# Retention, cross-attention and mixture-of-experts feed-forward over eight batches

A Trainium2 kernel in raw Bass, and a series of changes to it. Each change is traced through the code, then its result is given.

The kernel runs three stages one after another on `x_all`, which stays in SBUF: `retention`, `cross_attention` and `feed_forward`. Each stage gives every engine its own program, and counting semaphores order all accesses between engines. In cross-attention the tensor engine issues scores and value products and, between them, the items of a plan from `work_of`, which rotate through `W_BANKS` PSUM banks and are counted by `drained`. In the feed-forward stage `turn` transposes a normalised group into the `MISC` banks, `keep_xs` copies it to `xs`, the scalar engine and GpSimd split it into a rounded part and a rest, and `gate_up`, `silu`, `multiply` and `down` work on two alternating buffers. The first two groups are turned, copied and split by straight code ahead of the loops over `NG`.

## The inputs

The reference program's inputs, by name, type and shape:

~~~text
x: float32 [8, 512, 256]
ctx_1024: float32 [8, 1601, 256]
L0_attn_past_kv: float32 [16, 16, 16]
L0_attn_W_qkv: float32 [256, 768]
L0_attn_gn_weight: float32 [16]
L0_attn_gn_bias: float32 [16]
L0_xattn_Wq: float32 [256, 256]
L0_xattn_bq: float32 [256]
L0_xattn_Wk: float32 [256, 256]
L0_xattn_bk: float32 [256]
L0_xattn_Wv: float32 [256, 256]
L0_xattn_bv: float32 [256]
L0_xattn_Wo: float32 [256, 256]
L0_xattn_bo: float32 [256]
L0_ffn_gate_w: float32 [8, 256]
L0_ffn_lb_bias: float32 [8]
L0_ffn_expert_gate_w: float32 [8, 128, 256]
L0_ffn_expert_up_w: float32 [8, 128, 256]
L0_ffn_expert_down_w: float32 [8, 256, 128]
L0_ffn_shared_gate_w: float32 [256, 256]
L0_ffn_shared_up_w: float32 [256, 256]
L0_ffn_shared_down_w: float32 [256, 256]
~~~

## The kernel

This version passes the check below. Parts that the changes do not touch are left out, as marked.

~~~python
from contextlib import ExitStack
import numpy as np
import concourse.bass as bass
from concourse import mybir
F32 = mybir.dt.float32
BF16 = mybir.dt.bfloat16
F32R = mybir.dt.float32r
ALU = mybir.AluOpType
ACT = mybir.ActivationFunctionType
AX = mybir.AxisListType
P = 128
B, T, D, H = 8, 512, 256, 16
HD = D // H
TT = T // P
KT = D // P
HT = P // HD
NT = B * TT
S = 1601
SC = -(-S // P)
EPS = 1e-5
def widths(total, step):
    return [min(step, total - i) for i in range(0, total, step)]
R_BANKS = 6
SPLIT_PASSES = ((1, 0), (0, 1), (0, 0))
Y_BANKS = (7, 6)
R_ITEMS = 36
R_LINKS = 19
def retention(nc, x_all, ln2, io):
    with ExitStack() as ctx:
        def sb(name, shape, dt=F32):
            return ctx.enter_context(nc.sbuf_tensor(name, shape, dt))
        def sem(name):
            return ctx.enter_context(nc.semaphore(name))
        ps = ctx.enter_context(nc.psum_tensor("r_ps", [P, 8, 512], F32))
# ... lines 35 to 85 left out
        NCONST = 10
        block = ctx.enter_context(nc.Block())
        @block.sync
        def _(sp):
            sp.dma_start(x_all[:, 0:TT, :], io["x"][0].rearrange("(n p) d -> p n d", p=P)).then_inc(x_loaded, 16)
            sp.dma_start(ident[:], io["ident"]).then_inc(ident_loaded, 16)
            sp.dma_start(wqkv[:], io["wqkv"].rearrange("(k p) n -> p k n", p=P)).then_inc(rw_loaded, 16)
# ... lines 93 to 101 left out
        def _(pe):
            def v_of(c, f):
                return vz[:, c, f * HT // 2:(f + 1) * HT // 2, 0:4:3, :]
# ... lines 105 to 114 left out
            def stats(b):
                pe.wait_ge(stats_ready, b + 1)
                pe.matmul(ps[:, R_BANKS, 0:2], meanw[:], rs2[:], start=True, stop=True).then_inc(stats_filled, 1)
# ... lines 118 to 130 left out
            def batch(b, last=False):
# ... lines 132 to 134 left out
                def bank():
                    if not (first and KT + k[0] < R_BANKS):
                        pe.wait_ge(drained, start + (k[0] - R_BANKS + 1))
                    k[0] += 1
                    return (KT + k[0] - 1) % R_BANKS
                pe.wait_ge(drained, start if first else start - 1)
                for part in range(2):
                    if part and not first:
# ... lines 143 to 165 left out
                def states(c):
                    for f in range(KT):
                        o = bank()
                        pe.matmul(ps[:, o, 0:P], kd[:, c, f * P:(f + 1) * P],
                                  v_of(c, f), start=True, stop=True).then_inc(filled, 1)
# ... lines 171 to 216 left out
        @block.scalar
        def _(act):
            def root(n):
                act.wait_ge(var_ready, n)
                nc.scalar.activation(std[:], var[:], ACT.Sqrt).then_inc(std_ready, 1)
            def widen(b, f):
                act.wait_ge(drained, KT + b * R_ITEMS + (f + 1))
                for h in range(HT):
                    ins = nc.scalar.activation(qwide[:, f, h, :], qT[:, f, :], ACT.Copy, scale=headmask[:, h:h + 1])
                    ins.then_inc(q_wide, 1)
            act.wait_ge(rw_loaded, 16)
            nc.scalar.activation(w_parts[0][:], wqkv[:], ACT.Copy).then_inc(rw_rounded, 1)
            root(1)
            act.wait_ge(consts, 16 * NCONST)
            widen(0, 0)
            widen(0, 1)
# ... lines 233 to 246 left out
        def _(pool):
# ... lines 248 to 257 left out
            def group_norm(b):
                pool.wait_ge(affine_ready, b + 1)
                nc.gpsimd.tensor_tensor(pool_carrier[:], ga[:], gbm[:], ALU.add)
                for f in range(KT):
                    nc.gpsimd.tensor_scalar(y[:, f, :], rT[:, f, :], ga[:, f:f + 1], gbm[:, f:f + 1],
                                            ALU.mult, ALU.add).then_inc(y_ready, 1)
            decay_q(0)
            with pool.Fori(1, B) as b:
# ... lines 266 to 269 left out
        def _(dve):
            steps = [0]
            base = [0]
            def link(ins):
                steps[0] += 1
                ins.then_inc(link_r, 1)
                dve.wait_ge(link_r, base[0] + steps[0])
            def carry_wait():
                nc.vector.memset(carrier[:], 0.0)
            def row_moments(b):
# ... lines 280 to 285 left out
                link(ins)
                nc.vector.tensor_scalar(var[:], lmv[:, :, 1], EPS, None, ALU.add).then_inc(var_ready, 1)
            def normalise_moments(b):
                dve.wait_ge(x_loaded, b * 16 + 16)
                row_moments(b)
            def normalise(b, n):
                dve.wait_ge(std_ready, n)
                link(nc.vector.reciprocal(rstd[:], std[:]))
                for t in range(TT):
                    ins = nc.vector.tensor_scalar(xn[:, t, :], x_all[:, bass.ds(b * TT + t, 1), :].rearrange("p o d -> p (o d)"),
                                                  lmv[:, t, 0:1], rstd[:, t:t + 1], ALU.subtract, ALU.mult)
                ins.then_inc(xn_ready, 1)
            def second_moments(b):
                for half in range(2):
                    dve.wait_ge(y_filled, b * 2 + (half + 1))
                    xb = x_all[:, bass.ds(b * TT + 2 * half, 2), :]
                    nc.vector.tensor_tensor(xb, xb, ps[:, Y_BANKS[half], :].rearrange("p (t d) -> p t d", t=2),
                                            ALU.add).then_inc(x1_ready, 1)
                dve.wait_ge(x1_ready, b * 2 + 2)
                carry_wait()
                row_moments(b)
            def keep_second(b, n):
                out = ln2[:, bass.ts(b, TT), :]
                nc.vector.tensor_copy(out[:, :, 0], lmv[:, :, 0])
                dve.wait_ge(std_ready, n)
                link(nc.vector.reciprocal(out[:, :, 1], std[:]))
            def batch_moments(items):
# ... lines 313 to 316 left out
                nc.vector.scalar_tensor_tensor(out=rs2[:, 1:2], in0=rmv[:, 0:1], scalar=rmv[:, 0:1],
                                               in1=rmv[:, 1:2], op0=ALU.mult, op1=ALU.add).then_inc(stats_ready, 1)
            def batch_variance(b):
                dve.wait_ge(stats_filled, b + 1)
                link(nc.vector.tensor_copy(gs2[:], ps[:, R_BANKS, 0:2]))
                link(nc.vector.tensor_scalar(rmv[:, 0:1], gs2[:, 0:1], gs2[:, 0:1], None, ALU.mult))
                link(nc.vector.tensor_scalar(rmv[:, 1:2], gs2[:, 1:2], rmv[:, 0:1], EPS, ALU.subtract, ALU.add))
                nc.vector.tensor_copy(var[:], rmv[:, 1:2].broadcast_to([P, TT])).then_inc(var_ready, 1)
            def batch_affine(n):
                dve.wait_ge(std_ready, n)
                link(nc.vector.reciprocal(rstd[:], std[:]))
                link(nc.vector.tensor_scalar(ga[:], gw[:], rstd[:, 0:1], None, ALU.mult))
                link(nc.vector.tensor_scalar(gbm[:], ga[:], gs2[:, 0:1], None, ALU.mult))
                nc.vector.tensor_tensor(gbm[:], gb[:], gbm[:], ALU.subtract).then_inc(affine_ready, 1)
            def keep_xnT(f, o):
                link(nc.vector.tensor_copy(xnT[0][:, f, :], ps[:, o, :]))
                nc.vector.tensor_tensor(xnT[1][:, f, :], ps[:, o, :], xnT[0][:, f, :],
                                        ALU.subtract).then_inc(drained, 1)
            def batch(b, roots, first=False, last=False):
                k = [0]
                start = KT + b * R_ITEMS
                def item():
                    dve.wait_ge(filled, start + (k[0] + 1))
                    k[0] += 1
                    return (KT + k[0] - 1) % R_BANKS
# ... lines 342 to 362 left out
                def states(c):
                    for f in range(KT):
# ... lines 365 to 368 left out
                        else:
                            link(nc.vector.tensor_tensor(stmp[:], ps[:, o, 0:P], blockmask[:], ALU.mult))
                            nc.vector.scalar_tensor_tensor(out=state[:, c + 1, f, :], in0=state[:, c, f, :],
                                                           scalar=chunkdecay[:, f:f + 1], in1=stmp[:],
                                                           op0=ALU.mult, op1=ALU.add).then_inc(drained, 1)
                            dve.wait_ge(drained, start + k[0])
                def output(c):
                    o = item()
                    nc.vector.tensor_copy(rT[:, :, c * P:(c + 1) * P],
                                          ps[:, o, 0:D].rearrange("p (f t) -> p f t", f=KT))
                    nc.vector.bn_stats(rbst[:, c, :], ps[:, o, 0:D]).then_inc(drained, 1)
                scores(0)
                scores(1)
# ... lines 382 to 430 left out
G = 4
GH = H // G
KPARTS = [0, 1, 0, 2, 0, 1]
QPARTS = [0, 0, 1, 0, 2, 1]
NB = len(KPARTS)
XR = NB * HD
MR = 3
FULL = S // 512
TAIL = S - FULL * 512
W_BANKS = 3
COLS = [(i * 512, w) for i, w in enumerate(widths(S, 512))]
V_RUNS = [(0, 2), (2, 2), (4, 2), (6, 2), (8, 2), (10, 1), (11, 1), (12, 1)]
SPLITS = KT + KT * len(COLS)
K_CHUNKS = (1, 3, 6, 8)
V_CHUNKS = ((1, 11), (1, 12), (2, 11), (2, 12), (3, 1), (3, 4), (3, 7), (3, 11))
def next_group_items(g):
    out = []
    for j in range(GH):
        out += [("max", g, j, t, i) for t in range(TT) for i in range(FULL)] + [("tails", g, j)]
    return out
def projection_items():
    q = [("xnT", f) for f in range(KT)] + [("q", f) for f in range(KT)]
    k = [("k", f, i) for f in range(KT) for i in range(len(COLS))]
    v = [("v", i) for i in range(len(V_RUNS))]
    return q, k, v
def work_of(prev, following):
    plan = [[[] for _ in range(SC)] for _ in range(G)]
    q, k, v = projection_items()
    if prev:
        plan[0][1].append(("norm", G - 1))
        plan[0][3] += [("oT", 0), ("oT", 1)]
        plan[0][5].append(("wo", 0))
        plan[0][6].append(("wo", 1))
    if following:
        plan[0][7] += q[0:2]
        late_q = [(0, 11), (0, 12)]
        for n, item in enumerate(k):
            plan[1 + n // len(COLS)][K_CHUNKS[n % len(COLS)]].append(item)
        for item, (g, c) in zip(q[2:4] + v, late_q + list(V_CHUNKS)):
            if c != SC - 2:
                plan[g][c].append(item)
    for g in range(1, G):
        plan[g][1].append(("norm", g - 1))
    for g in range(G):
        if g < G - 1 or following:
            todo = next_group_items((g + 1) % G)
            for c in range(SC - 2):
                m = 5 if c < 8 else 4
                plan[g][c] += todo[:m]
                todo = todo[m:]
            assert not todo
            plan[g][SC - 2].append(("shift", (g + 1) % G))
    if following:
        for item, (g, c) in zip(q[2:4] + v, late_q + list(V_CHUNKS)):
            if c == SC - 2:
                plan[g][c].append(item)
    return plan
def order(plan):
    return [item for group in plan for chunk in group for item in chunk]
def prologue_items():
    q, k, v = projection_items()
    return q + k + v + next_group_items(0) + [("shift", 0)]
N_PRO = len(prologue_items())
N_FIRST = len(order(work_of(False, True)))
N_MID = len(order(work_of(True, True)))
PREV = N_MID - N_FIRST
X_LINKS = 22
S_ITEMS = 2 * SC * G
def cross_attention(nc, x_all, ln2, io):
    assert N_MID % W_BANKS == 0
    with ExitStack() as ctx:
        def sb(name, shape, dt=F32):
            return ctx.enter_context(nc.sbuf_tensor(name, shape, dt))
        def sem(name):
            return ctx.enter_context(nc.semaphore(name))
        ps = ctx.enter_context(nc.psum_tensor("x_ps", [P, 8, 512], F32))
        PV, WORK = 4, 5
# ... lines 508 to 533 left out
        k_dram = nc.dram_tensor("k_parts", [B, KT, 3, P, S], BF16, kind="Internal").ap()
        q_dram = nc.dram_tensor("q_parts", [B, KT, 3, P, T], BF16, kind="Internal").ap()
# ... lines 536 to 546 left out
        NCONST = 9
        KQ = 16 * 2 * NB
        plans = {"first": work_of(False, True), "mid": work_of(True, True), "last": work_of(True, False)}
        def start_of(b):
            return N_PRO if isinstance(b, int) and b == 0 else b * N_MID + N_PRO - PREV
        def bank_of(b, n):
            return WORK + ((N_PRO if isinstance(b, int) and b == 0 else N_PRO - PREV) + n) % W_BANKS
        def position(kind, item):
            return order(plans[kind]).index(item)
# ... lines 556 to 565 left out
        def _(sp):
# ... lines 567 to 570 left out
            def load_ctx(b):
                sp.dma_start(ctxT[:], io["ctxT"][b].rearrange("(k p) c -> p k c", p=P)).then_inc(ctx_loaded, 16)
            def spill_q(b):
                sp.wait_ge(split_done, b * SPLITS + KT)
                sp.dma_start(q_dram[b].rearrange("k j p t -> p (k j) t"),
                             qp[:].rearrange("p k j t -> p (k j) t")).then_inc(q_spilled, 16)
            def spill_k(b, f):
                sp.wait_ge(split_done, b * SPLITS + KT + (f + 1) * len(COLS))
                sp.dma_start(k_dram[b, f].rearrange("j p t -> p j t"), kp[:, f]).then_inc(k_spilled[f], 16)
# ... lines 580 to 590 left out
            def attended(b, g):
                sp.wait_ge(s_filled, b * S_ITEMS + (g + 1) * 2 * SC)
            def load_shift(b, g, done):
                sp.wait_ge(drained, done)
                for j in range(GH):
                    sp.dma_start(qst[g][XR:XR + MR, j, :], mrows[j * MR:(j + 1) * MR, :]).then_inc(m_loaded, 16)
# ... lines 597 to 599 left out
            spill_q(0)
            for f in range(KT):
                spill_k(0, f)
                load_group(0, 2 * f)
                load_group(0, 2 * f + 1)
            load_shift(0, 0, N_PRO)
            def batch(b, kind):
                start = start_of(b)
                if kind != "last":
                    if kind == "first":
                        sp.wait_ge(drained, N_PRO)
                    else:
                        sp.wait_ge(drained, start)
                    load_ctx(b + 1)
                if kind != "first":
                    attended(b - 1, G - 1)
                    load_group(b, G - 1)
                for g in range(G):
                    if kind != "last":
                        if g == 1:
                            spill_q(b + 1)
                            spill_k(b + 1, 0)
                        if g >= 1:
                            if g > 1:
                                attended(b, g - 1)
                            load_group(b + 1, g - 1)
                        if g == 2:
                            spill_k(b + 1, 1)
                    if g < G - 1 or kind != "last":
                        load_shift(b, (g + 1) % G, start + (position(kind, ("shift", (g + 1) % G)) + 1))
# ... lines 630 to 634 left out
        def _(pe):
# ... lines 636 to 700 left out
            def batch(b, kind):
                start = start_of(b)
                plan = plans[kind]
                k = [0]
                def values(g, q):
                    if q == 0:
                        if not (kind == "first" and g == 0):
                            pe.wait_ge(pv_evac, b * G + g)
                        pe.wait_ge(v_ready, b * 2 * G + 2 * (g + 1))
                    pe.wait_ge(exp_done, b * S_ITEMS + (g * 2 * SC + 2 * (q + 1)))
                    w = min(P, S - q * P)
                    for j in range(GH):
                        slot = (g * 2 * SC + 2 * q + j // 2) % 4
                        m = pe.matmul(ps[32 * j:32 * j + HD + 1, PV, :], vst[g][0:w, q, j, :],
                                      probs[0:w, slot, j % 2, :], start=q == 0, stop=q == SC - 1)
                    m.then_inc(pv_used, 1)
                def fill(g, items):
                    for item in items:
                        nxt = (g + 1) % G
                        if item == ("max", nxt, 0, 0, 0):
                            pe.wait_ge(kq_loaded[nxt], (b + (g == G - 1)) * KQ + KQ)
                        if item[0] == "shift":
                            pe.wait_ge(mparts_ready, b * G + (g + 2))
                        if item[0] == "norm":
                            pe.wait_ge(pv_evac, b * G + g)
                        pe.wait_ge(drained, start + (k[0] - W_BANKS + 1))
                        work(item, bank_of(b, k[0]), b, b + 1, lambda i: start + (position(kind, i) + 1))
                        k[0] += 1
                for g in range(G):
                    pe.wait_ge(m_loaded, b * 16 * GH * G + 16 * GH * (g + 1))
                    for c in range(SC):
                        w = min(P, S - c * P)
                        for pair in range(2):
                            n = g * 2 * SC + 2 * c + pair
                            if not (kind == "first" and n < 2):
                                pe.wait_ge(exp_done, b * S_ITEMS + (n - 1))
                            for h in range(2):
                                m = pe.matmul(ps[0:w, 2 * (n % 2) + h, :], kst[g][:, 2 * pair + h, c * P:c * P + w],
                                              qst[g][:, 2 * pair + h, :], start=True, stop=True)
                            m.then_inc(s_filled, 1)
                            if c != SC - 2:
                                fill(g, plan[g][c][0:2] if pair == 0 else plan[g][c][2:3])
                        if c:
                            values(g, c - 1)
                        fill(g, plan[g][c] if c == SC - 2 else plan[g][c][3:])
                    values(g, SC - 1)
            batch(0, "first")
            with pe.Fori(1, B - 1) as b:
                batch(b, "mid")
            batch(B - 1, "last")
            n = start_of(B - 1) + len(order(plans["last"]))
            end = [("norm", G - 1), ("oT", 0), ("oT", 1), ("wo", 0), ("wo", 1)]
            pe.wait_ge(pv_evac, B * G)
            for i, item in enumerate(end):
                pe.wait_ge(drained, n + i - W_BANKS + 1)
                work(item, WORK + (n + i) % W_BANKS, B - 1, B, lambda it: n + end.index(it) + 1)
        @block.scalar
        def _(act):
            def batch(b, kind):
                for g in range(G):
                    for c in range(SC):
                        w = min(P, S - c * P)
                        for pair in range(2):
                            n = g * 2 * SC + 2 * c + pair
                            act.wait_ge(s_filled, b * S_ITEMS + (n + 1))
                            if not (kind == "first" and n // 2 < 2):
                                act.wait_ge(pv_used, b * (S_ITEMS // 2) + (n // 2 - 1))
                            nc.scalar.activation(probs[0:w, n % 4, :, :], ps[0:w, 2 * (n % 2):2 * (n % 2) + 2, :],
                                                 ACT.Exp, scale=HD ** -0.5).then_inc(exp_done, 1)
# ... lines 770 to 773 left out
        def _(pool):
# ... lines 775 to 785 left out
            def place_v(g):
                for rows, lo, hi in ((P, 0, SC - 1), (S - (SC - 1) * P, SC - 1, SC)):
                    cols = slice(g * GH * HD, (g + 1) * GH * HD)
                    nc.gpsimd.tensor_tensor(
                        vst[g][0:rows, lo:hi, :, 0:HD],
                        v_all[0:rows, lo:hi, cols].rearrange("p c (j d) -> p c j d", d=HD),
                        bv[0:rows, cols].rearrange("p (j d) -> p j d", d=HD).unsqueeze(1).broadcast_to(
                            [rows, hi - lo, GH, HD]), ALU.add).then_inc(v_ready, 1)
            pool.wait_ge(ones_set, 6)
            at0 = lambda i: prologue_items().index(i) + 1
# ... lines 796 to 798 left out
            def batch(b, kind):
                start = start_of(b)
                at = lambda i: start + (position(kind, i) + 1)
                if kind != "first":
                    pool.wait_ge(pv_used, b * (S_ITEMS // 2))
                    place_v(G - 1)
                if kind != "last":
                    splits(b + 1, at)
                    pool.wait_ge(drained, at(("v", len(V_RUNS) - 1)))
                    for g in range(G - 1):
                        pool.wait_ge(pv_used, b * (S_ITEMS // 2) + SC * (g + 1))
                        place_v(g)
            batch(0, "first")
# ... lines 812 to 817 left out
            def link(ins):
                steps[0] += 1
                ins.then_inc(link_x, 1)
                dve.wait_ge(link_x, base[0] + steps[0])
            def normalise(b):
                for t in range(TT):
                    row = bass.ds(b * TT + t, 1)
                    ins = nc.vector.tensor_scalar(
                        xn[:, t, :], x_all[:, row, :].rearrange("p o d -> p (o d)"),
                        ln2[:, row, 0:1].rearrange("p o d -> p (o d)"), ln2[:, row, 1:2].rearrange("p o d -> p (o d)"),
                        ALU.subtract, ALU.mult)
                ins.then_inc(xn_ready, 1)
            def first_part(o, dst, bias, n, b1, w):
                nc.vector.tensor_scalar(dst, o[:, 0:w], bias, None, ALU.add)
                if not (isinstance(b1, int) and b1 == 0 and n < 2):
                    dve.wait_ge(split_done, b1 * SPLITS + (n - 1))
                return nc.vector.tensor_scalar(rest[:, n % 2, 0:w], o[:, 0:w], bias, None, ALU.add)
# ... lines 835 to 907 left out
            def evacuate(groups):
                dve.wait_ge(pv_used, groups)
                return nc.vector.tensor_copy(ou[:], ps[:, PV, :]).then_inc(pv_evac, 1)
            def batch(b, kind):
                start = start_of(b)
                plan = plans[kind]
                k = 0
                for g in range(G):
                    if not (kind == "first" and g == 0):
                        evacuate(b * (S_ITEMS // 2) + g * SC)
                    for c in range(SC):
                        if g == 0 and c == 5 and kind != "last":
                            normalise(b + 1)
                        for item in plan[g][c]:
                            work(item, bank_of(b, k), b, b + 1, start + (k + 1), b * G + (g + 1))
                            k += 1
# ... lines 924 to 936 left out
E = 8
TOPK = 2
SH = 2
HID = E + SH
NG = NT // TT
UNCHOSEN = -1e30
LEAD = 2
SHARED = SH * NG
def feed_forward(nc, x_all, io, out):
    with ExitStack() as ctx:
        def sb(name, shape, dt=F32):
            return ctx.enter_context(nc.sbuf_tensor(name, shape, dt))
        def sem(name):
            return ctx.enter_context(nc.semaphore(name))
        def parts(name, shape):
            return [sb(name + part, shape, F32R) for part in ("_rounded", "_rest")]
        ps = ctx.enter_context(nc.psum_tensor("f_ps", [P, 8, 512], F32))
        GATE, UP, DOWN, MISC = 0, 2, 4, 6
# ... lines 955 to 986 left out
        consts, stored, link_f = sem("f_consts"), sem("f_stored"), sem("f_link")
        var_ready, std_ready, xn_ready = sem("f_var"), sem("f_std_ready"), sem("f_xn_ready")
        turned, xs_drained, xnT_rounded, xnT_split = sem("turned"), sem("xs_drained"), sem("xnT_rounded"), sem("xnT_split")
        logits_filled, logits_drained = sem("logits_filled"), sem("logits_drained")
        logits_ready, score_ready, sums_ready, off_ready = (sem("logits_ready"), sem("score_ready"),
                                                            sem("sums_ready"), sem("off_ready"))
        sums_filled, off_filled, off_turned = sem("sums_filled"), sem("off_filled"), sem("off_turned")
        ws_loaded, w_loaded, w_rounded, w_split = sem("ws_loaded"), sem("w_loaded"), sem("w_rounded"), sem("w_split")
        wd_scaled = sem("wd_scaled")
        gate_filled, up_filled, silu_done, hid_done = (sem("gate_filled"), sem("up_filled"), sem("silu_done"),
                                                       sem("hid_done"))
        hid_rounded, hid_split, hid_used = sem("hid_rounded"), sem("hid_split"), sem("hid_used")
        down_filled, down_drained = sem("down_filled"), sem("down_drained")
        NCONST = 6
        ROOTS = (slice(0, TT), slice(TT, NT))
        S_SPLITS = 3
        def shared_parts(part):
            return (wg[part][:, :, E * P:], wu[part][:, :, E * P:], wd[part][:, E:, :])
        def routed(w):
            return w[:, :, 0:E * P]
        block = ctx.enter_context(nc.Block())
        @block.sync
        def _(sp):
            sp.dma_start(ident[:], io["ident"]).then_inc(consts, 16)
            for n, name in enumerate(("wg", "wu")):
                sp.dma_start(raw_s[:, n], io[name][:, E * P:].rearrange("(k p) n -> p k n", p=P)).then_inc(ws_loaded, 16)
            sp.dma_start(raw_s[:, 2], io["wd"][E * P:].rearrange("(k p) n -> p k n", p=P)).then_inc(ws_loaded, 16)
# ... lines 1014 to 1021 left out
            with sp.Fori(0, NG) as n:
                sp.wait_ge(down_drained, (NG + n) * 2 + 2)
                sp.dma_start(out[n].rearrange("(t p) d -> p t d", p=P), x_all[:, bass.ts(n, TT), :]).then_inc(stored, 16)
            sp.wait_ge(stored, 16 * NG)
        @block.tensor
        def _(pe):
            def product(out_, lhs, rhs, last=True):
# ... lines 1029 to 1032 left out
                return m
            def turn(n, first=False):
                pe.wait_ge(xn_ready, n + 1)
                if not first:
                    pe.wait_ge(logits_drained, n)
                for f in range(KT):
                    for t in range(TT):
                        m = pe.transpose(ps[:, MISC + f, t * P:(t + 1) * P], xn[:, t, f * P:(f + 1) * P], ident[:])
                    m.then_inc(turned, 1)
            def to_logits(n):
                pe.wait_ge(xs_drained, n * KT + KT)
                for t in range(TT):
                    for kk in range(KT):
                        m = pe.matmul(ps[:, MISC, t * E:(t + 1) * E], xs[:, kk, t * P:(t + 1) * P],
                                      gate_w[:, kk, :], start=kk == 0, stop=kk == KT - 1)
                m.then_inc(logits_filled, 1)
            def gate_up(n, j, number, buf, first=False):
                cols = bass.ts(n, T)
                if not first:
                    pe.wait_ge(silu_done, number - 1)
                m = product(ps[:, GATE + buf, :], lambda part, kk: wg[part][:, kk, j * P:(j + 1) * P],
                            lambda part, kk: xnT[part][:, kk, cols], j >= E)
                if j < E:
                    if j == 0:
                        pe.wait_ge(off_turned, n + 1)
                    m = pe.matmul(ps[:, GATE + buf, :], pickb[:, j * P:(j + 1) * P], offT[:], start=False, stop=True)
                m.then_inc(gate_filled, 1)
                if not first:
                    pe.wait_ge(hid_done, number - 1)
                product(ps[:, UP + buf, :], lambda part, kk: wu[part][:, kk, j * P:(j + 1) * P],
                        lambda part, kk: xnT[part][:, kk, cols]).then_inc(up_filled, 1)
            def down(j, number, buf, start, stop, group, first=False):
                pe.wait_ge(hid_split, number + 1)
                for t in range(TT):
                    if start and not first and t % 2 == 0:
                        pe.wait_ge(down_drained, group * 2 - 2 + (t // 2 + 1))
                    for n, (l, r) in enumerate(SPLIT_PASSES):
                        m = pe.matmul(ps[:, DOWN + t // 2, (t % 2) * D:(t % 2 + 1) * D],
                                      hid[l][:, buf, t * P:(t + 1) * P], wd[r][:, j, :],
                                      start=start and n == 0 and t % 2 == 0,
                                      stop=stop and n == len(SPLIT_PASSES) - 1 and t % 2 == 1, skip_group_check=True)
                    if stop and t == 1:
                        m.then_inc(down_filled, 1)
                m.then_inc(hid_used, 1)
            pe.wait_ge(consts, 16 * NCONST)
            turn(0, True)
            to_logits(0)
            pe.wait_ge(w_split, S_SPLITS)
            pe.wait_ge(xnT_split, KT)
            gate_up(0, E, 0, 0, True)
            turn(1)
            gate_up(0, E + 1, 1, 1, True)
            to_logits(1)
            down(E, 0, 0, True, False, 0, True)
            with pe.Fori(2, NG) as n:
                turn(n)
                pe.wait_ge(xnT_split, n * KT)
                gate_up(n - 1, E, n * SH - 2, 0)
                down(E + 1, n * SH - 3, 1, False, True, n - 2)
                to_logits(n)
                gate_up(n - 1, E + 1, n * SH - 1, 1)
                down(E, n * SH - 2, 0, True, False, n - 1)
            pe.wait_ge(xnT_split, NG * KT)
            gate_up(NG - 1, E, SHARED - 2, 0)
            down(E + 1, SHARED - 3, 1, False, True, NG - 2)
# ... lines 1098 to 1127 left out
        def _(act):
            def silu(number, buf, first=False):
                act.wait_ge(gate_filled, number + 1)
                if not first:
                    act.wait_ge(hid_done, number - 1)
                nc.scalar.activation(act_g[:, buf, :], ps[:, GATE + buf, :], ACT.Silu).then_inc(silu_done, 1)
            def round_hid(number, buf, first=False):
                act.wait_ge(hid_done, number + 1)
                if not first:
                    act.wait_ge(hid_used, number - 1)
                nc.scalar.activation(hid[0][:, buf, :], hid_whole[:, buf, :], ACT.Copy).then_inc(hid_rounded, 1)
            def round_xnT(n):
                for f in range(KT):
                    act.wait_ge(xs_drained, n * KT + (f + 1))
                    nc.scalar.activation(xnT[0][:, f, bass.ts(n, T)], xs[:, f, :], ACT.Copy).then_inc(xnT_rounded, 1)
            act.wait_ge(ws_loaded, 16 * S_SPLITS)
            for n, w in enumerate(shared_parts(0)):
                nc.scalar.activation(w, raw_s[:, n], ACT.Copy).then_inc(w_rounded, 1)
            for n, tiles in enumerate(ROOTS):
                act.wait_ge(var_ready, n + 1)
                nc.scalar.activation(std[:, tiles], mv[:, tiles, 1], ACT.Sqrt).then_inc(std_ready, 1)
                if n == 0:
                    round_xnT(0)
            for n, w in enumerate((wg, wu)):
                act.wait_ge(w_loaded, 16 * (n + 1))
                nc.scalar.activation(routed(w[0]), raw[:], ACT.Copy).then_inc(w_rounded, 1)
                if n == 0:
                    silu(0, 0, True)
                    round_hid(0, 0, True)
                    round_xnT(1)
                    silu(1, 1, True)
                    round_hid(1, 1, True)
            with act.Fori(2, NG) as n:
                round_xnT(n)
                for s in range(SH):
                    silu(n * SH - SH + s, s)
                    round_hid(n * SH - SH + s, s)
            act.wait_ge(logits_ready, 1)
            nc.scalar.activation(score[:], logits[:], ACT.Sigmoid).then_inc(score_ready, 1)
            for s in range(SH):
                silu(SHARED - SH + s, s)
                round_hid(SHARED - SH + s, s)
            for e in range(LEAD):
                silu(SHARED + e, e % 2)
            act.wait_ge(wd_scaled, 1)
            nc.scalar.activation(wd[0][:, 0:E, :], raw_d, ACT.Copy).then_inc(w_rounded, 1)
            round_hid(SHARED, 0)
            for e in range(LEAD, E):
                silu(SHARED + e, e % 2)
                round_hid(SHARED + e - 1, (e - 1) % 2)
            with act.Fori(1, NG) as n:
                for e in range(E):
                    silu(SHARED + n * E + e, e % 2)
                    round_hid(SHARED + n * E + e - 1, (e - 1) % 2)
            round_hid(SHARED + NG * E - 1, 1)
        @block.gpsimd
        def _(pool):
            def rest_xnT(n):
                for f in range(KT):
                    pool.wait_ge(xnT_rounded, n * KT + (f + 1))
                    cols = bass.ts(n, T)
                    nc.gpsimd.tensor_tensor(xnT[1][:, f, cols], xs[:, f, :], xnT[0][:, f, cols],
                                            ALU.subtract).then_inc(xnT_split, 1)
            def rest_hid(number, buf):
                pool.wait_ge(hid_rounded, number + 1)
                nc.gpsimd.tensor_tensor(hid[1][:, buf, :], hid_whole[:, buf, :], hid[0][:, buf, :],
                                        ALU.subtract).then_inc(hid_split, 1)
            for n, (rounded, rest) in enumerate(zip(shared_parts(0), shared_parts(1))):
                pool.wait_ge(w_rounded, n + 1)
                nc.gpsimd.tensor_tensor(rest, raw_s[:, n], rounded, ALU.subtract).then_inc(w_split, 1)
            rest_xnT(0)
            for n, w in enumerate((wg, wu)):
                pool.wait_ge(w_rounded, S_SPLITS + n + 1)
                nc.gpsimd.tensor_tensor(routed(w[1]), raw[:], routed(w[0]), ALU.subtract).then_inc(w_split, 1)
                if n == 0:
                    rest_hid(0, 0)
                    rest_xnT(1)
                    rest_hid(1, 1)
            with pool.Fori(2, NG) as n:
                rest_xnT(n)
                for s in range(SH):
                    rest_hid(n * SH - SH + s, s)
            for s in range(SH):
                rest_hid(SHARED - SH + s, s)
            pool.wait_ge(w_rounded, S_SPLITS + 3)
            nc.gpsimd.tensor_tensor(wd[1][:, 0:E, :], raw_d, wd[0][:, 0:E, :], ALU.subtract).then_inc(w_split, 1)
            with pool.Fori(0, NG) as n:
                for e in range(E):
                    rest_hid(SHARED + n * E + e, e % 2)
        @block.vector
        def _(dve):
            steps = [0]
            def link(ins):
                steps[0] += 1
                ins.then_inc(link_f, 1)
                dve.wait_ge(link_f, steps[0])
            def normalise(n):
                for t in range(TT):
                    row = bass.ds(n * TT + t, 1)
                    ins = nc.vector.tensor_scalar(
                        xn[:, t, :], x_all[:, row, :].rearrange("p o d -> p (o d)"),
                        mv[:, row, 0:1].rearrange("p o d -> p (o d)"), rstd[:, row], ALU.subtract, ALU.mult)
                ins.then_inc(xn_ready, 1)
            def keep_xs(n, first=False):
                for f in range(KT):
                    dve.wait_ge(turned, n * KT + (f + 1))
                    if not first:
                        dve.wait_ge(xnT_split, n * KT + (f + 1 - KT))
                    nc.vector.tensor_copy(xs[:, f, :], ps[:, MISC + f, :]).then_inc(xs_drained, 1)
            def keep_logits(n):
                dve.wait_ge(logits_filled, n + 1)
                nc.vector.tensor_tensor(logits[:, bass.ts(n, TT), :],
                                        ps[:, MISC, 0:TT * E].rearrange("p (t e) -> p t e", t=TT),
                                        lb[:].unsqueeze(1).broadcast_to([P, TT, E]), ALU.add).then_inc(logits_drained, 1)
            def multiply(number, buf, first=False):
                dve.wait_ge(up_filled, number + 1)
                dve.wait_ge(silu_done, number + 1)
                if not first:
                    dve.wait_ge(hid_split, number - 1)
                nc.vector.tensor_tensor(hid_whole[:, buf, :], ps[:, UP + buf, :], act_g[:, buf, :],
                                        ALU.mult).then_inc(hid_done, 1)
            def add_down(n, group, last_number):
                for half in range(2):
                    if half == 0:
                        dve.wait_ge(down_filled, group + 1)
                    else:
                        dve.wait_ge(hid_used, last_number + 1)
                    xb = x_all[:, bass.ds(n * TT + 2 * half, 2), :]
                    nc.vector.tensor_tensor(xb, xb, ps[:, DOWN + half, :].rearrange("p (t d) -> p t d", t=2),
                                            ALU.add).then_inc(down_drained, 1)
            def moments(n, tiles):
                for t in range(tiles.start, tiles.stop):
                    ins = nc.vector.bn_stats(bst[:, t, :], x_all[:, t, :])
                link(ins)
                for t in range(tiles.start, tiles.stop):
                    ins = nc.vector.bn_aggr(mv[:, t, :], bst[:, t, :])
                link(ins)
                nc.vector.tensor_scalar(mv[:, tiles, 1], mv[:, tiles, 1], EPS, None, ALU.add).then_inc(var_ready, 1)
                dve.wait_ge(std_ready, n)
                link(nc.vector.reciprocal(rstd[:, tiles], std[:, tiles]))
            moments(1, ROOTS[0])
            normalise(0)
            dve.wait_ge(consts, 16 * NCONST)
            keep_xs(0, True)
            moments(2, ROOTS[1])
            normalise(1)
            keep_logits(0)
            multiply(0, 0, True)
            keep_xs(1)
            normalise(2)
            multiply(1, 1, True)
            keep_logits(1)
            with dve.Fori(2, NG - 1) as n:
                keep_xs(n)
                normalise(n + 1)
                multiply(n * SH - 2, 0)
                add_down(n - 2, n - 2, n * SH - 3)
                keep_logits(n)
                multiply(n * SH - 1, 1)
            keep_xs(NG - 1)
            multiply(SHARED - SH - 2, 0)
            add_down(NG - 3, NG - 3, SHARED - SH - 3)
            keep_logits(NG - 1)
            multiply(SHARED - SH - 1, 1)
            dve.wait_ge(logits_drained, NG)
            nc.vector.memset(better[:], 0.0).then_inc(logits_ready, 1)
            multiply(SHARED - 2, 0)
            add_down(NG - 2, NG - 2, SHARED - 3)
            multiply(SHARED - 1, 1)
# ... lines 1297 to 1306 left out
            link(nc.vector.tensor_scalar(chosen[:], better[:], TOPK - 0.5, None, ALU.is_lt))
            nc.vector.tensor_scalar(off[:], chosen[:], -UNCHOSEN, UNCHOSEN, ALU.mult, ALU.add).then_inc(off_ready, 1)
            link(nc.vector.tensor_tensor(cmp[:], score[:], chosen[:], ALU.mult))
            link(nc.vector.tensor_reduce(out=total[:], in_=cmp[:], axis=AX.X, op=ALU.add))
# ... lines 1311 to 1314 left out
            nc.vector.tensor_reduce(out=sums[:, E:2 * E], in_=chosen[:].rearrange("p n e -> p e n"), axis=AX.X,
                                    op=ALU.add).then_inc(sums_ready, 1)
            def keep_off(n):
                dve.wait_ge(off_filled, n + 1)
                nc.vector.tensor_copy(offT[:], ps[0:E, MISC, :]).then_inc(off_turned, 1)
# ... lines 1320 to 1338 left out
def build(nc, io, out, stage=3):
    with ExitStack() as ctx:
        x_all = ctx.enter_context(nc.sbuf_tensor("x_all", [P, NT, D], F32))
        ln2 = ctx.enter_context(nc.sbuf_tensor("ln2", [P, NT, 2], F32))
# ... lines 1343 to 1347 left out
        else:
            with nc.semaphore("dbg") as dbg, nc.Block() as block:
                @block.sync
                def _(sp):
                    sp.dma_start(out.rearrange("b (n p) d -> p (b n) d", p=P), x_all[:]).then_inc(dbg, 16)
                    sp.wait_ge(dbg, 16)
def shape_constants(bf16):
# ... lines 1355 to 1376 left out
STAGE = 3
def kernel(**inputs):
# ... lines 1379 to 1382 left out
    def rows(v):
        return np.broadcast_to(v[None, :], (P, v.shape[0]))
# ... lines 1385 to 1410 left out
    for name in arrays:
        arrays[name] = np.ascontiguousarray(arrays[name])
        io[name] = nc.dram_tensor("in_" + name, arrays[name].shape,
                                  mybir.dt.from_np(arrays[name].dtype), kind="ExternalInput").ap()
    out = nc.dram_tensor("out_0", (B, T, D), F32, kind="ExternalOutput").ap()
# ... lines 1416 to 1419 left out
~~~

## The check

Each version is built for the chip and then run in the instruction-level simulator with its race detector on. The run must end, and the outputs must be finite and agree with the reference within bounds. A version can fail by a data race (a PSUM bank conflict among them), a semaphore race, a deadlock, NaN or inf, wrong values, a read of memory that it has not written, or a refusal by the build. The simulator fills memory that was never written with NaN and refuses most reads of bytes that still belong to an earlier tile.

## Change 1, to the kernel above

~~~diff
--- before.py
+++ after.py
@@ -998,7 +998,6 @@
         hid_rounded, hid_split, hid_used = sem("hid_rounded"), sem("hid_split"), sem("hid_used")
         down_filled, down_drained = sem("down_filled"), sem("down_drained")
         NCONST = 6
-        ROOTS = (slice(0, TT), slice(TT, NT))
         S_SPLITS = 3
         def shared_parts(part):
             return (wg[part][:, :, E * P:], wu[part][:, :, E * P:], wd[part][:, E:, :])
@@ -1077,12 +1076,12 @@
             pe.wait_ge(consts, 16 * NCONST)
             turn(0, True)
             to_logits(0)
+            turn(1)
             pe.wait_ge(w_split, S_SPLITS)
             pe.wait_ge(xnT_split, KT)
             gate_up(0, E, 0, 0, True)
-            turn(1)
+            to_logits(1)
             gate_up(0, E + 1, 1, 1, True)
-            to_logits(1)
             down(E, 0, 0, True, False, 0, True)
             with pe.Fori(2, NG) as n:
                 turn(n)
@@ -1143,20 +1142,17 @@
             act.wait_ge(ws_loaded, 16 * S_SPLITS)
             for n, w in enumerate(shared_parts(0)):
                 nc.scalar.activation(w, raw_s[:, n], ACT.Copy).then_inc(w_rounded, 1)
-            for n, tiles in enumerate(ROOTS):
-                act.wait_ge(var_ready, n + 1)
-                nc.scalar.activation(std[:, tiles], mv[:, tiles, 1], ACT.Sqrt).then_inc(std_ready, 1)
-                if n == 0:
-                    round_xnT(0)
+            act.wait_ge(var_ready, 1)
+            nc.scalar.activation(std[:], mv[:, :, 1], ACT.Sqrt).then_inc(std_ready, 1)
             for n, w in enumerate((wg, wu)):
                 act.wait_ge(w_loaded, 16 * (n + 1))
                 nc.scalar.activation(routed(w[0]), raw[:], ACT.Copy).then_inc(w_rounded, 1)
                 if n == 0:
-                    silu(0, 0, True)
-                    round_hid(0, 0, True)
-                    round_xnT(1)
-                    silu(1, 1, True)
-                    round_hid(1, 1, True)
+                    round_xnT(0)
+            round_xnT(1)
+            for s in range(SH):
+                silu(s, s, True)
+                round_hid(s, s, True)
             with act.Fori(2, NG) as n:
                 round_xnT(n)
                 for s in range(SH):
@@ -1195,14 +1191,14 @@
             for n, (rounded, rest) in enumerate(zip(shared_parts(0), shared_parts(1))):
                 pool.wait_ge(w_rounded, n + 1)
                 nc.gpsimd.tensor_tensor(rest, raw_s[:, n], rounded, ALU.subtract).then_inc(w_split, 1)
-            rest_xnT(0)
             for n, w in enumerate((wg, wu)):
                 pool.wait_ge(w_rounded, S_SPLITS + n + 1)
                 nc.gpsimd.tensor_tensor(routed(w[1]), raw[:], routed(w[0]), ALU.subtract).then_inc(w_split, 1)
                 if n == 0:
-                    rest_hid(0, 0)
-                    rest_xnT(1)
-                    rest_hid(1, 1)
+                    rest_xnT(0)
+            rest_xnT(1)
+            for s in range(SH):
+                rest_hid(s, s)
             with pool.Fori(2, NG) as n:
                 rest_xnT(n)
                 for s in range(SH):
@@ -1255,28 +1251,25 @@
                     xb = x_all[:, bass.ds(n * TT + 2 * half, 2), :]
                     nc.vector.tensor_tensor(xb, xb, ps[:, DOWN + half, :].rearrange("p (t d) -> p t d", t=2),
                                             ALU.add).then_inc(down_drained, 1)
-            def moments(n, tiles):
-                for t in range(tiles.start, tiles.stop):
-                    ins = nc.vector.bn_stats(bst[:, t, :], x_all[:, t, :])
-                link(ins)
-                for t in range(tiles.start, tiles.stop):
-                    ins = nc.vector.bn_aggr(mv[:, t, :], bst[:, t, :])
-                link(ins)
-                nc.vector.tensor_scalar(mv[:, tiles, 1], mv[:, tiles, 1], EPS, None, ALU.add).then_inc(var_ready, 1)
-                dve.wait_ge(std_ready, n)
-                link(nc.vector.reciprocal(rstd[:, tiles], std[:, tiles]))
-            moments(1, ROOTS[0])
+            for t in range(NT):
+                ins = nc.vector.bn_stats(bst[:, t, :], x_all[:, t, :])
+            link(ins)
+            for t in range(NT):
+                ins = nc.vector.bn_aggr(mv[:, t, :], bst[:, t, :])
+            link(ins)
+            nc.vector.tensor_scalar(mv[:, :, 1], mv[:, :, 1], EPS, None, ALU.add).then_inc(var_ready, 1)
+            dve.wait_ge(std_ready, 1)
+            link(nc.vector.reciprocal(rstd[:], std[:]))
             normalise(0)
             dve.wait_ge(consts, 16 * NCONST)
             keep_xs(0, True)
-            moments(2, ROOTS[1])
             normalise(1)
             keep_logits(0)
-            multiply(0, 0, True)
             keep_xs(1)
             normalise(2)
+            multiply(0, 0, True)
+            keep_logits(1)
             multiply(1, 1, True)
-            keep_logits(1)
             with dve.Fori(2, NG - 1) as n:
                 keep_xs(n)
                 normalise(n + 1)
~~~

The feed-forward start-up now takes all square roots in one `Sqrt`, issues `turn(1)` before the first `gate_up`, and reorders the opening calls on the scalar, GpSimd and vector engines to match. Two things are to be checked: whether `turn(1)` writes the `MISC` banks only after `keep_logits(0)` has read them, and whether the waits linking `round_xnT(1)`, `keep_xs(1)`, `rest_xnT(0)` and `silu` form no cycle.

`turn` writes banks `MISC + f`, which are 6 and 7. `keep_xs(0, True)` reads both, and `to_logits(0)` waits for `xs_drained` 2 before it writes bank 6. `keep_logits(0)` reads that bank and raises `logits_drained` to 1. `turn(1)` waits for `logits_drained` 1 and `xn_ready` 2, so both banks have been read before its transposes write them.

On the vector engine `normalise(1)` and `keep_logits(0)` stand before `keep_xs(1)`, which waits for `turned` 3 and 4 from `turn(1)` and for `xnT_split` 1 and 2 from `rest_xnT(0)`. The latter waits for `xnT_rounded` 1 and 2, which `round_xnT(0)` raises once `xs_drained` is 1 and 2.

`keep_xs(1)` then brings `xs_drained` to 4 and releases `round_xnT(1)` and `to_logits(1)`. `silu(0)` follows on `gate_filled` 1, from a `gate_up` that needed `w_split` 3 and `xnT_split` 2. `multiply(0, 0, True)` waits for `silu_done` after `keep_xs(1)` in the vector queue, so the chain runs forward and does not close. The single `Sqrt` raises `std_ready` to the 1 that is awaited.

Verdict: it passes the check.

Result: the version passed the check.

## Change 2, on top of change 1

~~~diff
--- before.py
+++ after.py
@@ -442,7 +442,7 @@
 V_RUNS = [(0, 2), (2, 2), (4, 2), (6, 2), (8, 2), (10, 1), (11, 1), (12, 1)]
 SPLITS = KT + KT * len(COLS)
 K_CHUNKS = (1, 3, 6, 8)
-V_CHUNKS = ((1, 11), (1, 12), (2, 11), (2, 12), (3, 1), (3, 4), (3, 7), (3, 11))
+V_CHUNKS = ((1, 12), (1, 12), (2, 12), (2, 12), (3, 1), (3, 3), (3, 6), (3, 8))
 def next_group_items(g):
     out = []
     for j in range(GH):
@@ -609,7 +609,7 @@
                     if kind == "first":
                         sp.wait_ge(drained, N_PRO)
                     else:
-                        sp.wait_ge(drained, start)
+                        sp.wait_ge(drained, start - 1)
                     load_ctx(b + 1)
                 if kind != "first":
                     attended(b - 1, G - 1)
@@ -738,11 +738,10 @@
                                 m = pe.matmul(ps[0:w, 2 * (n % 2) + h, :], kst[g][:, 2 * pair + h, c * P:c * P + w],
                                               qst[g][:, 2 * pair + h, :], start=True, stop=True)
                             m.then_inc(s_filled, 1)
-                            if c != SC - 2:
-                                fill(g, plan[g][c][0:2] if pair == 0 else plan[g][c][2:3])
+                            fill(g, plan[g][c][0:2] if pair == 0 else plan[g][c][2:3])
                         if c:
                             values(g, c - 1)
-                        fill(g, plan[g][c] if c == SC - 2 else plan[g][c][3:])
+                        fill(g, plan[g][c][3:])
                     values(g, SC - 1)
             batch(0, "first")
             with pe.Fori(1, B - 1) as b:
~~~

The change moves most value projections to other chunks through `V_CHUNKS`, lets `load_ctx` wait for `start - 1`, and gives chunk `SC - 2` the same `fill` slices as other chunks. Two things are to be checked: whether every read of `ctxT` is finished when `drained` reaches `start - 1`, and whether `mparts_ready` can reach the shift item's count without the second pair's scores in that chunk.

`SC` is 13, so `SC - 2` is 11. Each group's 52 `next_group_items` fill chunks 0 to 10, as 8 × 5 + 3 × 4, and the shift goes to chunk 11. The new `V_CHUNKS` name no chunk 11: the last `v` item opens chunk 8 of group 3, `plan[3][11]` holds the shift alone and `plan[3][12]` is empty. The last item before `start` is therefore `("shift", 0)`, which works on the maxima behind `mparts_ready`, while `ctxT` feeds the `k` and `v` projections. The vector engine drains in plan order, so `start - 1` leaves only that shift open, and the last `v` item lies 13 places ahead of it.

In chunk 11 the shift is now issued after the first pair's scores. Its maxima come from the 52 `max` and `tails` items, all issued by chunk 10. The vector engine walks the same list, and its wait on value products, `evacuate`, stands at the group's start and asks for `g * SC` steps, those of earlier groups. The parts thus come from matmuls already ahead of the first pair, and the second pair is not among their inputs.

Verdict: it passes the check.

Result: the version passed the check.

## Change 3, to the kernel above

~~~diff
--- before.py
+++ after.py
@@ -1152,11 +1152,11 @@
                 act.wait_ge(w_loaded, 16 * (n + 1))
                 nc.scalar.activation(routed(w[0]), raw[:], ACT.Copy).then_inc(w_rounded, 1)
                 if n == 0:
-                    silu(0, 0, True)
-                    round_hid(0, 0, True)
-                    round_xnT(1)
-                    silu(1, 1, True)
-                    round_hid(1, 1, True)
+                    round_xnT(0)
+            round_xnT(1)
+            for s in range(SH):
+                silu(s, s, True)
+                round_hid(s, s, True)
             with act.Fori(2, NG) as n:
                 round_xnT(n)
                 for s in range(SH):
~~~

On the scalar engine, the change puts `round_xnT(0)` after the `wg` rounding and `round_xnT(1)` after both weight roundings, with the first two `silu` and `round_hid` calls following. Two things are to be checked: whether each `xnT_rounded` count that `rest_xnT` awaits stands for that group's rounding, and whether `round_xnT(1)` can finish without needing `multiply(0, 0, True)`, which waits on `silu_done`.

The loop over `ROOTS` is kept, and it already calls `round_xnT(0)` when `n == 0`. The new line calls it again after the `wg` rounding. `xnT_rounded` is 2 after the first call and 4 after the second, so the counts 3 and 4 that `rest_xnT(1)` awaits stand for group 0.

The second call writes `xnT[0]`, columns 0 to 511, after a wait for `xs_drained` 1 that `keep_xs(0, True)` met long before. `gate_up(0, E, 0, 0, True)` reads those columns in its gate and up products once `w_split` is 3 and `xnT_split` is 2. Between its two calls the scalar engine waits for `var_ready` 2 and `w_loaded` 16, and neither follows those products. Write and reads are unordered, a data race. `xs` still holds group 0, so the bytes stored are the same, but the check still counts the missing order as a race.

At the second place `round_xnT(1)` waits for `xs_drained` 3 from `keep_xs(1)`, which is queued behind `multiply(0, 0, True)`. That waits for `silu_done` 1, from a `silu` behind `round_xnT(1)`. This circle hangs a chip as well, but it stands later in the scalar queue, so the race is met first.

Verdict: it fails with a data race.

Result: the version failed with a data race.

~~~text
RaceCondition: Single-core race (core 0)
WRITE(f_xnT_rounded) without proper synchronization with prior op READ(f_xnT_rounded) which is PE instruction #7603, but this WRITE is only synchronized with PE instructions through #7584.
Prior Instruction I-10218 :  PE Matmult out=[dt.float32@f_ps_set+1024:[[4096, 128], [1, 512]]] in=[dt.float32r@f_xnT_rounded_set:[[8192, 128], [1, 512]], dt.float32r@f_wu_rounded_set+1024:[[2560, 128], [1, 128]]] start_tensor_calc=False stop_tensor_calc=False tile_size=(128, 128) tile_position=(0, 0) 
Current Instruction I-11017 : ACT Activation wait:S[xs_drained]>=1 out=[dt.float32r@f_xnT_rounded_set:[[8192, 128], [1, 512]]] in=[dt.float32@f_xs_set:[[1024, 128], [1, 512]], 0, 1, 0] func=ActivationFunctionType.Copy  update:S[xnT_rounded]++1
~~~

## Change 4, on top of change 2

~~~diff
--- before.py
+++ after.py
@@ -463,12 +463,12 @@
         plan[0][6].append(("wo", 1))
     if following:
         plan[0][7] += q[0:2]
-        late_q = [(0, 11), (0, 12)]
+        plan[0][10].append(q[2])
+        plan[0][12].append(q[3])
         for n, item in enumerate(k):
             plan[1 + n // len(COLS)][K_CHUNKS[n % len(COLS)]].append(item)
-        for item, (g, c) in zip(q[2:4] + v, late_q + list(V_CHUNKS)):
-            if c != SC - 2:
-                plan[g][c].append(item)
+        for item, (g, c) in zip(v, V_CHUNKS):
+            plan[g][c].append(item)
     for g in range(1, G):
         plan[g][1].append(("norm", g - 1))
     for g in range(G):
@@ -480,10 +480,6 @@
                 todo = todo[m:]
             assert not todo
             plan[g][SC - 2].append(("shift", (g + 1) % G))
-    if following:
-        for item, (g, c) in zip(q[2:4] + v, late_q + list(V_CHUNKS)):
-            if c == SC - 2:
-                plan[g][c].append(item)
     return plan
 def order(plan):
     return [item for group in plan for chunk in group for item in chunk]
@@ -1075,7 +1071,6 @@
             pe.wait_ge(consts, 16 * NCONST)
             turn(0, True)
             to_logits(0)
-            turn(1)
             pe.wait_ge(w_split, S_SPLITS)
             pe.wait_ge(xnT_split, KT)
             gate_up(0, E, 0, 0, True)
~~~

In `work_of` the late query projections are placed in chunks 10 and 12 of group 0 and `v` items are placed in one loop, while `turn(1)` before the first `gate_up` is removed. Two things are to be checked: whether each `q` item still follows the `xnT` items it reads, and whether `turned` and `xs_drained` reach the counts that `keep_xs(1)` and `to_logits(1)` await.

In `work_of` the two `xnT` items stand in chunk 7 of group 0, ahead of five `max` or `tails` items. Chunks 8 and 9 hold four each, and `q[2]` now opens chunk 10, 14 places after the second `xnT`. `fill` waits for `drained` at `start + (k[0] - W_BANKS + 1)`, so all but the two items just ahead are drained, and `q[3]` in chunk 12 comes later still. The `q` items follow what they read.

In `feed_forward` the version it starts from had one `turn(1)`, between `to_logits(0)` and the `w_split` wait, and this diff deletes it. `turn(0, True)` leaves `turned` at 2, and `keep_xs(0, True)` leaves `xs_drained` at 2.

After its first `gate_up` the tensor engine enters `to_logits(1)` and waits for `xs_drained` 4. `keep_xs(1)` would raise it, but the vector engine waits there for `turned` 3. The next `turn` is `turn(2)` inside the loop, behind `to_logits(1)` in the tensor queue. The circle is closed. The scalar engine is caught too, in `round_xnT(1)` at `xs_drained` 3.

Verdict: it deadlocks.

Result: the version deadlocked.

~~~text
DeadlockException: Deadlock detected!
simulate(): machine quiescent with 51 timeline(s) still parked — deadlock:
  core 0 I-10221: parked on DeviceAcquire { device: Engine { engine: PE, component: WAIT_STAGE }, role: OTHER, parts: DeviceParts { mask: 65535, mode: 0 } }
  core 0 I-10221: parked on SemWait { wait: SyncWait { sync_type: semaphore, id: 153, ant_name: Some("xs_drained"), wait_mode: sem_ge_imm, wait_value: Some(4), wait_reg: None }, receive_overhead_ns: 29 }
  core 0 I-10222: parked on DeviceAcquire { device: Engine { engine: PE, component: WAIT_STAGE }, role: OTHER, parts: DeviceParts { mask: 65535, mode: 0 } }
  core 0 I-10223: parked on DeviceAcquire { device: Engine { engine: PE, component: WAIT_STAGE }, role: OTHER, parts: DeviceParts { mask: 65535, mode: 0 } }
[cut]
~~~

## Change 5, on top of change 1

~~~diff
--- before.py
+++ after.py
@@ -442,7 +442,7 @@
 V_RUNS = [(0, 2), (2, 2), (4, 2), (6, 2), (8, 2), (10, 1), (11, 1), (12, 1)]
 SPLITS = KT + KT * len(COLS)
 K_CHUNKS = (1, 3, 6, 8)
-V_CHUNKS = ((1, 11), (1, 12), (2, 11), (2, 12), (3, 1), (3, 4), (3, 7), (3, 11))
+V_CHUNKS = ((1, 12), (1, 12), (2, 12), (2, 12), (3, 1), (3, 3), (3, 6), (3, 8))
 def next_group_items(g):
     out = []
     for j in range(GH):
@@ -463,12 +463,12 @@
         plan[0][6].append(("wo", 1))
     if following:
         plan[0][7] += q[0:2]
-        late_q = [(0, 11), (0, 12)]
+        plan[0][10].append(q[2])
+        plan[0][12].append(q[3])
         for n, item in enumerate(k):
             plan[1 + n // len(COLS)][K_CHUNKS[n % len(COLS)]].append(item)
-        for item, (g, c) in zip(q[2:4] + v, late_q + list(V_CHUNKS)):
-            if c != SC - 2:
-                plan[g][c].append(item)
+        for item, (g, c) in zip(v, V_CHUNKS):
+            plan[g][c].append(item)
     for g in range(1, G):
         plan[g][1].append(("norm", g - 1))
     for g in range(G):
@@ -480,10 +480,6 @@
                 todo = todo[m:]
             assert not todo
             plan[g][SC - 2].append(("shift", (g + 1) % G))
-    if following:
-        for item, (g, c) in zip(q[2:4] + v, late_q + list(V_CHUNKS)):
-            if c == SC - 2:
-                plan[g][c].append(item)
     return plan
 def order(plan):
     return [item for group in plan for chunk in group for item in chunk]
@@ -609,7 +605,7 @@
                     if kind == "first":
                         sp.wait_ge(drained, N_PRO)
                     else:
-                        sp.wait_ge(drained, start)
+                        sp.wait_ge(drained, start - 1)
                     load_ctx(b + 1)
                 if kind != "first":
                     attended(b - 1, G - 1)
@@ -998,6 +994,7 @@
         hid_rounded, hid_split, hid_used = sem("hid_rounded"), sem("hid_split"), sem("hid_used")
         down_filled, down_drained = sem("down_filled"), sem("down_drained")
         NCONST = 6
+        ROOTS = (slice(0, TT), slice(TT, NT))
         S_SPLITS = 3
         def shared_parts(part):
             return (wg[part][:, :, E * P:], wu[part][:, :, E * P:], wd[part][:, E:, :])
~~~

The change reassigns chunks for the value and late query projections in `V_CHUNKS` and `work_of`, makes `load_ctx` wait for `start - 1`, and defines `ROOTS` in `feed_forward`. Two things are to be checked: whether the last item of each batch's plan leaves `ctxT` unread, so that `start - 1` covers all its readers, and whether each `q` item follows the `xnT` drains it needs.

`SC - 2` is 11, and the new `V_CHUNKS` name chunks 12, 1, 3, 6 and 8. In group 3 the last `v` item opens chunk 8, 12 `max` or `tails` items follow through chunk 10, `plan[3][11]` holds `("shift", 0)` and `plan[3][12]` is empty. A first or mid plan therefore ends with the shift, which works on the maxima behind `mparts_ready`; `ctxT` belongs to the `k` and `v` projections. `drained` rises in plan order, so at `start - 1` every item but that shift is drained and the readers of `ctxT` are done.

The `xnT` items open chunk 7 of group 0. Five items follow them there, and chunks 8 and 9 hold four each, so `q[2]` at the head of chunk 10 stands 14 places after the second `xnT`. The bank wait in `fill` already demands every item up to three places back, which covers both drains. `q[3]` in chunk 12 stands further on.

The mid plan still counts 8 + 4 + 8 + 8 + 208 + 4 = 240 items, a multiple of `W_BANKS`, so the assertion holds. In the version it starts from all users of `ROOTS` are gone, and the tuple emits no instruction.

Verdict: it passes the check.

Result: the version passed the check.

## Change 6, on top of change 2

~~~diff
--- before.py
+++ after.py
@@ -442,7 +442,7 @@
 V_RUNS = [(0, 2), (2, 2), (4, 2), (6, 2), (8, 2), (10, 1), (11, 1), (12, 1)]
 SPLITS = KT + KT * len(COLS)
 K_CHUNKS = (1, 3, 6, 8)
-V_CHUNKS = ((1, 12), (1, 12), (2, 12), (2, 12), (3, 1), (3, 3), (3, 6), (3, 8))
+V_CHUNKS = ((1, 11), (1, 12), (2, 11), (2, 12), (3, 1), (3, 4), (3, 7), (3, 11))
 def next_group_items(g):
     out = []
     for j in range(GH):
@@ -609,7 +609,7 @@
                     if kind == "first":
                         sp.wait_ge(drained, N_PRO)
                     else:
-                        sp.wait_ge(drained, start - 1)
+                        sp.wait_ge(drained, start)
                     load_ctx(b + 1)
                 if kind != "first":
                     attended(b - 1, G - 1)
~~~

The change restores the earlier `V_CHUNKS` and the `load_ctx` wait for `start`, and keeps the uniform `fill` slices for chunk `SC - 2`. Two things are to be checked: whether the shift item's `mparts_ready` wait, issued after the first pair there, needs no later tensor-engine work, and whether `load_ctx` rewrites `ctxT` only after the `v` item behind the last shift has read it.

With `SC - 2` = 11, `plan[g][11]` holds the shift first and then one late item: `q[2]` in group 0, `v[0]`, `v[2]` and `v[7]` in groups 1 to 3. The slice `[0:2]` issues both after the first pair's scores. The shift's wait asks `mparts_ready` for `b * G + (g + 2)`. The maxima behind it are the 52 `max` and `tails` items of the next group, spread as 8 × 5 + 3 × 4 over chunks 0 to 10, so their matmuls stand ahead of chunk 11 in the tensor queue. The vector engine drains them from the same plan, and its `evacuate` wait lies at the group's start, on `pv_used` for groups already finished. The second pair feeds none of this.

`v[7]` stands behind the shift in `plan[3][11]`, and `plan[3][12]` is empty, so it is a batch's last item. `load_ctx` waits for `drained` at `start`, which for the first mid batch is `N_PRO` plus all 235 items of the first plan. That count includes the drain of `v[7]`, which follows the matmuls that read `ctxT`. The wait precedes `load_ctx(b + 1)` on the same queue, so the rewrite comes after the read.

Verdict: it passes the check.

Result: the version passed the check.
